# A change to a kernel

A Trainium2 kernel in raw Bass for eight cores. Each change is traced through the code before it is run; then its result is given, and at the end why.

## The inputs

The reference program's inputs, by name, type and shape, before any split over the cores:

~~~text
L0_attn_x: float32 [4, 1024, 256]
L0_attn_Wq: float32 [256, 256]
L0_attn_bq: float32 [256]
L0_attn_Wk: float32 [256, 256]
L0_attn_bk: float32 [256]
L0_attn_Wv: float32 [256, 256]
L0_attn_bv: float32 [256]
L0_attn_W1: float32 [256, 256]
L0_attn_b1: float32 [256]
L0_attn_W2: float32 [1024, 256]
L0_attn_b2: float32 [1024]
L0_attn_W3: float32 [256, 1024]
L0_attn_b3: float32 [256]
L0_ffn_Wq: float32 [256, 256]
L0_ffn_Wk: float32 [256, 256]
L0_ffn_Wv: float32 [256, 256]
L0_ffn_Wo: float32 [256, 256]
L0_ffn_g1: float32 [256]
L0_ffn_b1: float32 [256]
L0_ffn_g2: float32 [256]
L0_ffn_b2: float32 [256]
L0_ffn_Wg: float32 [256, 8]
L0_ffn_W1: float32 [8, 256, 128]
L0_ffn_W2: float32 [8, 128, 256]
~~~

## The kernel

This version passes the check below. Parts that the changes do not touch are left out, as marked.

~~~python
import math
from contextlib import ExitStack
import concourse.bass as bass
from concourse import mybir
ACT = mybir.ActivationFunctionType
ALU = mybir.AluOpType
AX = mybir.AxisListType
F32 = mybir.dt.float32
F32R = mybir.dt.float32r
BF16 = mybir.dt.bfloat16
U32 = mybir.dt.uint32
CORES = 8
P = 128
NB, S, D = 4, 1024, 256
HID = 1024
NH, DK = 16, 16
NE, EH = 8, 128
T = S // P
K = D // P
HALF = 512
C = S // HALF
TH = T // C
M2 = HID // P
LN_EPS = 1e-5
NORM_FLOOR = 1e-24
PARTS = 2
NPOS = 3
STACK = NPOS * DK
SHIFT_ROWS = 2
ROWS = 64
RING = 10
SLOTS = 4
VW = 32
QUARTER = HALF // 4
class LayerNorm:
    def __init__(self, sb, nc, name, mhalf, groups, once=None, twice=0):
# ... lines 37 to 43 left out
        self.stats_done = nc.alloc_semaphore(f"{name}_stats_done")
        self.moments_done = nc.alloc_semaphore(f"{name}_moments_done")
        self.spread_done = nc.alloc_semaphore(f"{name}_spread_done")
        self.rstd_ready = nc.alloc_semaphore(f"{name}_rstd_ready")
    def tile_stats(self, dve, t, src):
        dve.bn_stats(self.stats[:, t, :], src).then_inc(self.stats_done, 1)
    def moments(self, dve, g):
        some = self.groups[g]
        dve.wait_ge(self.stats_done, some.stop)
        for t in some:
            dve.bn_aggr(self.mean_var[:, t, :], self.stats[:, t, :]).then_inc(self.moments_done, 1)
        dve.wait_ge(self.moments_done, some.stop)
        tiles = slice(some.start, some.stop)
        for u in self.columns[g]:
            scale, add = ((1.0, LN_EPS), (1.0 + LN_EPS, LN_EPS * LN_EPS))[u]
            dve.tensor_scalar(self.spread[:, tiles, u], self.mean_var[:, tiles, 1], scale, add, ALU.mult, ALU.add)\
                .then_inc(self.spread_done, 1)
    def roots(self, pool, g):
        some, columns = self.groups[g], self.columns[g]
        tiles, factors = slice(some.start, some.stop), slice(columns[0], columns[-1] + 1)
        pool.wait_ge(self.spread_done, sum(len(c) for c in self.columns[:g + 1]))
        pool.tensor_tensor(self.rstd[:, tiles, factors], self.spread[:, tiles, factors],
                           self.mhalf[:, 0:len(some) * len(columns)].rearrange("p (t u) -> p t u", u=len(columns)),
                           ALU.pow).then_inc(self.rstd_ready, 1)
    def wait_roots(self, eng, g):
        eng.wait_ge(self.rstd_ready, g + 1)
    def normalise(self, dve, t, dst, src, factor=0):
        return dve.tensor_scalar(dst, src, self.mean_var[:, t, 0:1], self.rstd[:, t, factor:factor + 1],
                                 ALU.subtract, ALU.mult)
def three_products(pe, out, w, m, first, last):
    pe.matmul(out, w[0], m[0], start=first, stop=False)
    pe.matmul(out, w[0], m[1], start=False, stop=False)
    return pe.matmul(out, w[1], m[0], start=False, stop=last)
def build(nc, a, out):
    with ExitStack() as ctx:
        def sb(name, shape, dt=F32):
            return ctx.enter_context(nc.sbuf_tensor(name, shape, dt))
        size = {F32: 4, F32R: 4, BF16: 2}
        def region(*layers):
            held, buffers = [], []
            for layer in layers:
                held.append(sum(math.prod(shape[1:]) * size[dt] for _, shape, dt in layer))
            for layer in layers[:-1]:
                with ExitStack() as layer_ctx:
                    buffers += [layer_ctx.enter_context(nc.sbuf_tensor(*buffer)) for buffer in layer]
            buffers += [sb(*buffer) for buffer in layers[-1]]
            if held[-1] < max(held):
                sb(f"{layers[-1][0][0]}_room", [P, (max(held) - held[-1]) // 4])
            return buffers
        def weight_pair(name, shape):
            hi = sb(f"{name}_hi", shape, F32R)
            lo, raw = region([(f"{name}_lo", shape, F32R)], [(f"{name}_raw", shape, F32)])
            return (hi, lo), raw
        def flat(buffer):
            return buffer[:, :, :].rearrange("p a b -> p (a b)")
        def semaphore(name):
            return nc.alloc_semaphore(name)
        ident = sb("ident", [P, P])
# ... lines 102 to 152 left out
        negated = flat(squares)[0:SHIFT_ROWS * TH, 0:2 * P].bitcast(F32R).rearrange("r (u p) -> r u p", u=2)
# ... lines 154 to 158 left out
        banks = ctx.enter_context(nc.psum_tensor("banks", [P, 8, HALF], F32))
        X, Y = 0, 4
        maxima = sb("maxima", [P, 2, TH])
        shift_parts = sb("shift_parts", [P, 2, SHIFT_ROWS * TH], F32R)
# ... lines 163 to 177 left out
        loaded = {n: semaphore(f"{n}_loaded") for n in weights if n != "WqkT"}
        wqk_loaded = [semaphore(f"wqk_loaded{k}") for k in range(K)]
        turn = {n: i for i, n in enumerate(loaded)}
        first_hi_cut, first_cut = semaphore("wqk_hi_cut"), semaphore("wqk_cut")
        hi_cut, later_cut = (semaphore(f"weights_{n}") for n in ("hi_cut", "later_cut"))
        def load_weights(eng, n):
            eng.dma_start(weights[n][2][:, :, :], a[n].rearrange("(k p) n -> p k n", p=P))\
                .then_inc(loaded[n], 16)
        def cut_weights_hi(act, n):
            hi, lo, raw = weights[n]
            act.wait_ge(loaded[n], 16)
            act.activation(hi[:, :, :], raw[:, :, :], ACT.Copy).then_inc(hi_cut, 1)
        def cut_weights_lo(eng, n):
            hi, lo, raw = weights[n]
            eng.wait_ge(hi_cut, turn[n] + 1)
            eng.tensor_tensor(lo[:, :, :], raw[:, :, :], hi[:, :, :].bitcast(F32), ALU.subtract)\
                .then_inc(later_cut, 1)
        def wait_weights(pe, n):
            pe.wait_ge(later_cut, turn[n] + 1)
        ident_zeroed, ident_ready = semaphore("ident_zeroed"), semaphore("ident_ready")
        consts, ones_set = semaphore("consts_loaded"), semaphore("v_ones_set")
        rows_loaded, rows_spread, rows_copied = (semaphore(f"bias_rows_{n}") for n in ("loaded", "spread", "copied"))
# ... lines 200 to 207 left out
        x_loaded = [semaphore(f"x_loaded{g}") for g in range(PAIRS)]
        x_normed = semaphore("x_normed")
        xT_ready, xT_hi, xT_lo = (semaphore(f"xT_{n}") for n in ("ready", "hi", "lo"))
        qk_ready, qk_biased = semaphore("qk_ready"), semaphore("qk_biased")
        squared, floored, rnorm_ready = semaphore("squared"), semaphore("floored"), semaphore("rnorm_ready")
        q_scaled = semaphore("q_scaled")
        v_ready, v_hi, v_lo = semaphore("v_ready"), semaphore("v_hi"), semaphore("v_lo")
        fold_ready, fold_hi, fold_lo = semaphore("fold_ready"), semaphore("fold_hi"), semaphore("fold_lo")
        w1_rows_loaded, moved = semaphore("w1_rows_loaded"), semaphore("b1_moved_steps")
        qkT_ready, qkT_hi, qkT_lo = (semaphore(f"qkT_{n}") for n in ("ready", "hi", "lo"))
        tile_ready, f32_done = semaphore("tile_ready"), semaphore("f32_done")
        hi_done, lo_done = semaphore("hi_done"), semaphore("lo_done")
        o_ready, den_inverted, o_done = semaphore("o_ready"), semaphore("den_inverted"), semaphore("o_done")
        h3_ready, h3_biased, h3_normed = semaphore("h3_ready"), semaphore("h3_biased"), semaphore("h3_normed")
        x1_done = semaphore("x1_done")
        prepared, rows_zeroed = semaphore("buffers_prepared"), semaphore("last_rows_zeroed")
        wo_last_loaded, last_ready = semaphore("wo_last_loaded"), semaphore("last_heads_ready")
        wo_added, last_added = semaphore("wo_added"), semaphore("last_heads_added")
        last_scaled, last_part_added = semaphore("last_head_scaled"), semaphore("last_head_part_added")
        a_normed, z_done = semaphore("a_normed"), semaphore("z_done")
        unit_hi, rest_done, again_done = semaphore("unit_hi"), semaphore("rest_done"), semaphore("unit_again")
        unit_ready = semaphore("unit_ready")
        av_ready, av_copied, vh_ready = semaphore("av_ready"), semaphore("av_copied"), semaphore("vh_ready")
        q_loaded = [semaphore(f"q_loaded{n}") for n in range(SLOTS)]
        k_loaded = [semaphore(f"k_loaded{n}") for n in range(SLOTS)]
        shift_loaded = [semaphore(f"shift_loaded{n}") for n in range(SLOTS)]
        max_ready, max_read = semaphore("max_ready"), semaphore("max_read")
        shift_hi_done, shift_cut = semaphore("shift_hi_done"), semaphore("shift_cut")
        negated_done = semaphore("negated_done")
        st_ready, exp_done, pv_done = semaphore("st_ready"), semaphore("exp_done"), semaphore("pv_done")
        o_copied = semaphore("o_copied")
        inv_done = semaphore("inv_done")
        aoT_ready = semaphore("aoT_ready")
        aoT_hi, aoT_lo = semaphore("aoT_hi"), semaphore("aoT_lo")
        wo_ready, m_normed = semaphore("wo_ready"), semaphore("m_normed")
        xfT_ready, xf_done, xf_hi, xf_lo = (semaphore(f"xf_{n}") for n in ("ready", "done", "hi", "lo"))
        gate_ready, choose, gap_exp_done = semaphore("gate_ready"), semaphore("choose"), semaphore("gap_exp_done")
        up_ready, up_hi, up_lo = semaphore("up_ready"), semaphore("up_hi"), semaphore("up_lo")
        down_ready, y_summed, y_normed = semaphore("down_ready"), semaphore("y_summed"), semaphore("y_normed")
        part_scaled, part_added = semaphore("part_scaled"), semaphore("part_added")
        out_done, out_stored = semaphore("out_done"), semaphore("out_stored")
        CUT_P = [0, T]
        CUT_H1 = [2 * T, 2 * T + K + M2]
        CUT_H2 = [2 * T + K, 2 * T + 2 * K + M2]
        CUT_A = 2 * (T + K + M2)
        def bank_of(n):
            if n < 2 * T:
                return X + n % 4
            for c in range(C):
                if CUT_H1[c] <= n < CUT_H1[c] + K:
                    return Y + n - CUT_H1[c]
            return Y + (n - CUT_H2[0]) % 4 if n < CUT_H1[1] else X + (n - CUT_H2[1]) % 4
        AX_BANK = (X, Y + 2)
        UNITS = ((1, 0, 0, 2), (1, 1, 0, 3), (0, 0, 0, 0), (0, 1, 0, 1), (1, 0, 1, 2), (1, 1, 1, 3))
        EARLY_UNITS = 4
        AV_BANK = (4, 5, 0, 1)
        AGAIN_AT = (1, 2)
        def unit_block(n, at):
            which, m, c, _ = UNITS[n]
            return key_blocks[c][:, NPOS * m + at, :] if which else query_blocks[m][:, at, :]
        ST, ST_BANKS, PV = 4, 3, 7
        DIRECT = 2
        WO_BANK, LAST_BANK = 2, ((1, 6, 2, 0), (5, 3, 1, 6))
        GATE_BANK, UP_BANK, DOWN_BANK, FINAL_BANK = 6, (7, 0, 1), (2, 4), (7, 0, 1, 4)
        def last_out(n, t):
            return banks[:, LAST_BANK[n][t], 0:D]
        def max_bank_turns():
            yield from (("tile", 0, q) for q in range(TH))
            yield "maxima", 0
            yield from (("tile", 1, q) for q in range(TH))
            for j in range(NH - 2):
                yield "tile", j + 2, 0
                yield "maxima", j + 1
                yield "tile", j + 2, 1
                yield "tile", j + 2, 2
                if j > 0:
                    yield "head", j - 1
                yield "tile", j + 2, 3
            yield from (("maxima", NH - 1), ("head", NH - 3), ("head", NH - 2), ("head", NH - 1))
        TURNS = list(max_bank_turns())
        STEP = {turn: n + 1 for n, turn in enumerate(TURNS)}
        READ = {turn: n + 1 for n, turn in enumerate(t for t in TURNS if t[0] != "maxima")}
        LATE_BANK = {STEP["head", NH - 3]: 3, STEP["head", NH - 2]: 0, STEP["head", NH - 1]: 4}
        def max_bank(step):
            return LATE_BANK.get(step, 2 * ((step - 1) % 2))
        def wait_turn(eng, step):
            turn = TURNS[step - 1]
            if turn[0] == "maxima":
                eng.wait_ge(negated_done, turn[1] + 1)
            else:
                eng.wait_ge(max_read, READ[turn])
        def key_tile(s):
            return s // 2 + TH * (s % 2)
        def group_rows(g, many):
            return slice(ROWS * g, ROWS * g + many)
# ... lines 303 to 306 left out
        def _(sp):
            def load_keys(j, c):
                m, row, to = j // (NH // K), DK * (j % (NH // K)), ROWS * c
                sp.dma_start(k_stack[to:to + STACK, j % SLOTS, :].bitcast(F32),
                             key_blocks[c][row:row + DK, NPOS * m:NPOS * m + NPOS, :].bitcast(F32))\
                    .then_inc(k_loaded[j % SLOTS], 16)
            def load_queries(j):
                m, row = j // (NH // K), DK * (j % (NH // K))
                for g in range(2):
                    sp.dma_start(q_stack[ROWS * g:ROWS * g + STACK, j % SLOTS, :].bitcast(F32),
                                 query_blocks[m][row:row + DK, :, :].bitcast(F32)).then_inc(q_loaded[j % SLOTS], 16)
            def load_shift(j):
                sp.wait_ge(negated_done, j + 1)
                for g in range(2):
                    row = ROWS * g + STACK
                    sp.dma_start(q_stack[row:row + SHIFT_ROWS, j % SLOTS, :].bitcast(F32), negated[:, j % 2, :].bitcast(F32))\
                        .then_inc(shift_loaded[j % SLOTS], 16)
            def load_rows(g):
                two = slice(pairs[g].start, pairs[g].stop)
                sp.dma_start(x_in[:, two, :], xb[:, two, :]).then_inc(x_loaded[g], 16)
# ... lines 327 to 346 left out
            def wait_unit(n):
                sp.wait_ge(rest_done, n + 1)
                sp.wait_ge(again_done, n + 1)
# ... lines 350 to 382 left out
        def _(pool):
            pool.memset(mhalf[:, :], -0.5).then_inc(ident_zeroed, 1)
            pool.memset(ident[:, :], 0.0).then_inc(ident_zeroed, 1)
            pool.wait_ge(ident_zeroed, 2)
            pool.affine_select(out=ident[:, :], in_=ident[:, :], compare_op=ALU.not_equal, fill=1.0, base=0,
                               pattern=[[-1, P]], channel_multiplier=1).then_inc(ident_ready, 1)
            pool.memset(ones_line[:, :], 1.0).then_inc(ident_ready, 1)
# ... lines 390 to 421 left out
            cut_weights_lo(pool, "Uo")
            def cut_shift(j):
                parts = shift_parts[:, j % 2, :].rearrange("p (n t) -> p n t", n=SHIFT_ROWS)
                pool.wait_ge(max_read, READ["tile", j, TH - 1])
                if j >= 2:
                    pool.wait_ge(max_ready, STEP["maxima", j - 2])
                pool.tensor_copy(parts[:, 0, :], maxima[:, j % 2, :]).then_inc(shift_hi_done, 1)
                pool.wait_ge(shift_hi_done, j + 1)
                pool.tensor_tensor(parts[:, 1, :], maxima[:, j % 2, :], parts[:, 0, :].bitcast(F32), ALU.subtract)\
                    .then_inc(shift_cut, 1)
            def head_values(j):
                if j >= 2:
                    pool.wait_ge(pv_done, 4 * (j - 1))
                pool.tensor_copy(vh[:, j % 2, :, 0:DK], rows_v[:, :, DK * j:DK * j + DK]).then_inc(vh_ready, 1)
            pool.wait_ge(av_copied, T // 2)
            pool.wait_ge(prepared, 4)
            pool.memset(o_rows[:, :, D - DIRECT * DK:D], 0.0).then_inc(rows_zeroed, 1)
            for j in range(NH):
                cut_shift(j)
# ... lines 441 to 449 left out
            for e in range(NE - 1):
                pool.wait_ge(part_scaled, 2 * (e + 1))
                if e > 0:
                    pool.wait_ge(part_added, e)
                pool.tensor_tensor(y_rows[:, late, :], moe_part[:, e % 2, :, :], (y_rows if e else z)[:, late, :],
                                   ALU.add).then_inc(part_added, 1)
            for t in range(TH):
                ln_o.roots(pool, t)
        @block.scalar
        def _(act):
            def cut_hi(n, hi):
                act.wait_ge(f32_done, n + 1)
                act.activation(hi, f32[:, n % 2, :], ACT.Copy).then_inc(hi_done, 1)
            def make(n, bank, func, **kw):
                if n < CUT_A:
                    act.wait_ge(tile_ready, n + 1)
                if n >= 2:
                    act.wait_ge(lo_done, n - 1)
                act.activation(f32[:, n % 2, :], banks[:, bank, :], func, **kw).then_inc(f32_done, 1)
            def x_transposed_hi(c):
                for k in range(K):
                    act.wait_ge(xT_ready, K * c + k + 1)
                    act.activation(xT[0][:, k, HALF * c:HALF * c + HALF], banks[:, X + K * c + k, :], ACT.Copy)\
                        .then_inc(xT_hi, 1)
            def values_hi(n):
                act.wait_ge(v_ready, n + 1)
                act.activation(v[0][:, 2 * n:2 * n + 2, 0:D], banks[:, X + n, :].rearrange("p (u d) -> p u d", u=2),
                               ACT.Copy).then_inc(v_hi, 1)
            def qk_transposed_hi(tiles):
                for n in tiles:
                    which, c, k = 1 - n // (C * K), n // K % 2, n % K
                    act.wait_ge(qkT_ready, n + 1)
                    act.activation((qT, kT)[which][0][:, k, HALF * c:HALF * c + HALF], banks[:, Y + n % 4, :],
                                   ACT.Copy).then_inc(qkT_hi, 1)
            def scale_q(c):
                act.wait_ge(rnorm_ready, c + 1)
                for t in halves[c]:
                    act.activation(qk[:, t, 0:D], qk[:, t, 0:D], ACT.Copy, scale=rnorm[:, t, 0:1])\
                        .then_inc(q_scaled, 1)
            def probabilities(c, tiles):
                for kt in tiles:
                    n = CUT_P[c] + kt
                    make(n, bank_of(n), ACT.Exp, scale=rnorm[:, kt, 1:2])
                    cut_hi(n, wide[0][:, kt, :])
            def hidden_1(c):
                for m in range(K):
                    n = CUT_H1[c] + m
                    make(n, bank_of(n), ACT.Relu, bias=b1_moved[:, 1, m:m + 1])
                    cut_hi(n, h1T[0][:, m, :])
            def hidden_2(c):
                for m in range(M2):
                    n = CUT_H2[c] + m
                    make(n, bank_of(n), ACT.Relu, bias=b2_col[:, m:m + 1])
                    cut_hi(n, wide[0][:, m, :])
            act.dma_start(bias_line[:, :], a["bias_line"]).then_inc(rows_loaded, 16)
            act.wait_ge(rows_spread, 1)
            act.activation(bqk_row, banks[:, Y + 2, :], ACT.Copy).then_inc(rows_copied, 1)
            act.activation(bv_row, banks[:, Y + 3, 0:D], ACT.Copy).then_inc(rows_copied, 1)
            act.activation(b3_row[:, :], banks[:, Y + 3, D:2 * D], ACT.Copy).then_inc(rows_copied, 1)
            for k in range(K):
                act.wait_ge(wqk_loaded[k], 16)
                act.activation(wqk[0][:, k, :], wqk_raw[:, k, :], ACT.Copy).then_inc(first_hi_cut, 1)
            x_transposed_hi(0)
            cut_weights_hi(act, "Wv")
            cut_weights_hi(act, "W1T")
            x_transposed_hi(1)
            act.wait_ge(fold_ready, 1)
            act.activation(flat(wv[0]), banks[:, X, :], ACT.Copy).then_inc(fold_hi, 1)
            for t in range(T):
                act.wait_ge(qk_biased, t + 1)
# ... lines 520 to 546 left out
            def attention_input(c):
                for k in range(K):
                    n = CUT_A + K * c + k
                    act.wait_ge(tile_ready, n + 1)
                    make(n, AX_BANK[c] + k, ACT.Identity, bias=col["b1"][:, k:k + 1], scale=col["g1"][:, k:k + 1])
                    cut_hi(n, axT[0][:, k, HALF * c:HALF * c + HALF])
            def unit_first(n):
                which, m, c, bank = UNITS[n]
                act.wait_ge(unit_ready, n + 1)
                act.activation(unit_block(n, 0), banks[:, bank, :], ACT.Copy,
                               scale=1.0 if which else DK ** -0.5).then_inc(unit_hi, 1)
            def values_copied(n):
                act.wait_ge(av_ready, n + 1)
                act.activation(rows_v[:, 2 * n:2 * n + 2, :],
                               banks[:, AV_BANK[n], :].rearrange("p (u d) -> p u d", u=2), ACT.Copy)\
                    .then_inc(av_copied, 1)
            attention_input(0)
# ... lines 564 to 573 left out
            def exponential(j, s):
                n = T * j + s
                act.wait_ge(st_ready, n + 1)
                if n >= RING:
                    act.wait_ge(pv_done, (n - RING) // 2 + 1)
                act.activation(probs[:, n % RING, :], banks[:, ST + n % ST_BANKS, :], ACT.Exp).then_inc(exp_done, 1)
            def copy_shift(j):
                step = STEP["maxima", j]
                act.wait_ge(max_ready, step)
                if j >= 2:
                    act.wait_ge(shift_loaded[(j - 2) % SLOTS], 16 * 2 * ((j - 2) // SLOTS + 1))
                act.activation(negated[:, j % 2, :], banks[0:SHIFT_ROWS * TH, max_bank(step), 0:P], ACT.Copy,
                               scale=-1.0)\
                    .then_inc(negated_done, 1)
            def copy_o(j):
                act.wait_ge(pv_done, 4 * (j + 1))
                if j >= 2:
                    act.wait_ge(max_ready, STEP["head", j - 2])
                act.activation(o_out[:, j % 2, :], banks[:, PV, 0:QUARTER], ACT.Copy).then_inc(o_copied, 1)
            def attention_hi(k):
                act.wait_ge(aoT_ready, k + 1)
                act.activation(aoT[0][:, k, :], banks[:, k, :], ACT.Copy).then_inc(aoT_hi, 1)
            copy_shift(0)
            for j in range(NH):
                for kt in range(T):
                    exponential(j, kt)
                    if kt == 3 and j + 1 < NH:
                        copy_shift(j + 1)
                    if kt == 3 and j > 0:
                        copy_o(j - 1)
                    if (j, kt) in ((NH - 2, 4), (NH - 1, 1)):
                        attention_hi(j - (NH - 2))
            copy_o(NH - 1)
            act.wait_ge(max_read, READ["head", NH - 1])
            for t in (2, 3):
                act.wait_ge(last_ready, TH + t + 1)
                act.activation(moe_part[:, 0, t - 2, :], last_out(1, t), ACT.Copy, scale=inv_sum[:, 1, t:t + 1])\
                    .then_inc(last_scaled, 1)
            for k in range(K):
# ... lines 613 to 615 left out
            for k in range(K):
                act.wait_ge(xf_done, k + 1)
                act.activation(xfT[0][:, k, :], xf32[:, k, :], ACT.Copy).then_inc(xf_hi, 1)
            def expert_hi(e):
                act.wait_ge(up_ready, e + 1)
                act.activation(hidden[0][:, e, :], banks[:, UP_BANK[e % 3], :], ACT.Relu).then_inc(up_hi, 1)
            def expert_scaled(e):
                act.wait_ge(down_ready, 2 * (e + 1))
                if e >= 2:
                    act.wait_ge(part_added, e - 1)
                for u in range(2):
                    act.activation(moe_part[:, e % 2, u, :], banks[:, DOWN_BANK[e % 2] + 1, D * u:D * u + D], ACT.Copy,
                                   scale=cw[:, 2 + u, e:e + 1]).then_inc(part_scaled, 1)
            act.wait_ge(choose, 6)
# ... lines 630 to 638 left out
        def _(dve):
            def cut_lo(n, hi, lo):
                dve.wait_ge(hi_done, n + 1)
                dve.tensor_tensor(lo, f32[:, n % 2, :], hi.bitcast(F32), ALU.subtract).then_inc(lo_done, 1)
            def cut_many(first, tiles, dst):
                for m in tiles:
                    cut_lo(first + m, dst[0][:, m, :], dst[1][:, m, :])
            def attention_rows(c):
                for t in halves[c]:
                    bank = banks[:, (Y, X)[c] + t % 4, :]
                    dve.wait_ge(o_ready, t + 1)
                    dve.reciprocal(rden[:, t:t + 1], bank[:, D:D + 1]).then_inc(den_inverted, 1)
                    dve.wait_ge(den_inverted, t + 1)
                    dve.tensor_scalar(tok[:, t, :], bank[:, 0:D], rden[:, t:t + 1], None, ALU.mult)\
                        .then_inc(o_done, 1)
            def values_lo(n):
                two = slice(2 * n, 2 * n + 2)
                dve.wait_ge(v_hi, n + 1)
                dve.tensor_tensor(v[1][:, two, 0:D], banks[:, X + n, :].rearrange("p (u d) -> p u d", u=2), v[0][:, two, 0:D].bitcast(F32),
                                  ALU.subtract).then_inc(v_lo, 1)
            def floor_norms(c):
                half = slice(TH * c, TH * c + TH)
                dve.wait_ge(squared, 2 * TH * (c + 1))
                dve.tensor_scalar(ssq_floor[:, half, :], ssq[:, half, :], NORM_FLOOR, None, ALU.max)\
                    .then_inc(floored, 1)
            def qk_transposed_lo(n):
                which, c, k = 1 - n // (C * K), n // K % 2, n % K
                half = slice(HALF * c, HALF * c + HALF)
                dst = (qT, kT)[which]
                dve.wait_ge(qkT_hi, n + 1)
                dve.tensor_tensor(dst[1][:, k, half], banks[:, Y + n % 4, :], dst[0][:, k, half].bitcast(F32),
                                  ALU.subtract).then_inc(qkT_lo, 1)
            def mlp_rows(c, tiles):
                for t in tiles:
                    dve.wait_ge(h3_ready, t + 1)
                    dve.tensor_tensor(tok[:, t, :], banks[:, (X, Y)[c] + t % 4, 0:D], b3_row[:, :], ALU.add)\
                        .then_inc(h3_biased, 1)
                    dve.wait_ge(h3_biased, t + 1)
                    ln_out.tile_stats(dve, t, tok[:, t, :])
            def first_residual(g):
                ln_out.wait_roots(dve, g)
                for t in pairs[g]:
                    ln_out.normalise(dve, t, tok[:, t, :], tok[:, t, :]).then_inc(h3_normed, 1)
                for t in pairs[g]:
                    dve.wait_ge(h3_normed, t + 1)
                    dve.tensor_tensor(tok[:, t, :], tok[:, t, :], x_in[:, t, :], ALU.add).then_inc(x1_done, 1)
                for t in pairs[g]:
                    dve.wait_ge(x1_done, t + 1)
                    ln_z.tile_stats(dve, t, tok[:, t, :])
                ln_z.moments(dve, g)
            def attention_input(g):
                ln_z.wait_roots(dve, g)
                for t in pairs[g]:
                    ln_z.normalise(dve, t, a_rows[:, t, :], tok[:, t, :], 1).then_inc(a_normed, 1)
            def attention_input_lo(c):
                for k in range(K):
                    half = slice(HALF * c, HALF * c + HALF)
                    cut_lo(CUT_A + K * c + k, axT[0][:, k, half], axT[1][:, k, half])
            def unit_rest(n):
                which, m, c, bank = UNITS[n]
                dve.wait_ge(unit_hi, n + 1)
                dve.scalar_tensor_tensor(out=unit_block(n, 2 - which), in0=banks[:, bank, :],
                                         scalar=1.0 if which else DK ** -0.5, in1=unit_block(n, 0).bitcast(F32),
                                         op0=ALU.mult, op1=ALU.subtract).then_inc(rest_done, 1)
            def input_moments(g):
                dve.wait_ge(x_loaded[g], 16)
                for t in pairs[g]:
                    ln_in.tile_stats(dve, t, x_in[:, t, :])
                ln_in.moments(dve, g)
            def input_rows(g):
                ln_in.wait_roots(dve, g)
                for t in pairs[g]:
                    ln_in.normalise(dve, t, xn[:, t, :], x_in[:, t, :]).then_inc(x_normed, 1)
            def x_transposed_lo(c):
                half = slice(HALF * c, HALF * c + HALF)
                for k in range(K):
                    dve.wait_ge(xT_hi, K * c + k + 1)
                    dve.tensor_tensor(xT[1][:, k, half], banks[:, X + K * c + k, :], xT[0][:, k, half].bitcast(F32),
                                      ALU.subtract).then_inc(xT_lo, 1)
# ... lines 718 to 795 left out
            unit_rest(5)
            def tile_maximum(j, q):
                step = STEP["tile", j, q]
                dve.wait_ge(max_ready, step)
                if q == 0 and j >= 2:
                    dve.wait_ge(shift_cut, j - 1)
                dve.tensor_reduce(maxima[:, j % 2, q:q + 1], banks[:, max_bank(step):max_bank(step) + 2, :],
                                  AX.XY, ALU.max).then_inc(max_read, 1)
            def divide_head(j):
                step = STEP["head", j]
                turned = banks[:, max_bank(step), 0:P].rearrange("p (u r) -> p u r", u=TH)
                dve.wait_ge(max_ready, step)
                if j >= NH - DIRECT:
                    dve.reciprocal(inv_sum[:, j % 2, :], turned[:, :, DK]).then_inc(max_read, 1)
                    return
                dve.reciprocal(inv_sum[:, j % 2, :], turned[:, :, DK]).then_inc(inv_done, 1)
                dve.wait_ge(inv_done, j + 1)
                dve.tensor_tensor(o_rows[:, :, DK * j:DK * j + DK], turned[:, :, 0:DK],
                                  inv_sum[:, j % 2, :].unsqueeze(2).to_broadcast([P, TH, DK]), ALU.mult)\
                    .then_inc(max_read, 1)
            def attention_lo(k):
                dve.wait_ge(aoT_hi, k + 1)
                dve.tensor_tensor(aoT[1][:, k, :], banks[:, k, :], aoT[0][:, k, :].bitcast(F32), ALU.subtract)\
                    .then_inc(aoT_lo, 1)
            def add_wo(k, two):
                rows = z[:, 2 * two:2 * two + 2, :]
                dve.wait_ge(wo_ready, 2 * k + two + 1)
                if k > 0:
                    dve.wait_ge(wo_added, two + 1)
                dve.tensor_tensor(rows, banks[:, WO_BANK + two, :].rearrange("p (t d) -> p t d", t=2), rows, ALU.add)\
                    .then_inc(wo_added, 1)
            for q in range(TH):
                tile_maximum(0, q)
            for q in range(TH):
                tile_maximum(1, q)
            for j in range(NH - 2):
                tile_maximum(j + 2, 0)
                tile_maximum(j + 2, 1)
                tile_maximum(j + 2, 2)
                if j > 0:
                    divide_head(j - 1)
                tile_maximum(j + 2, 3)
            attention_lo(0)
            divide_head(NH - 3)
            dve.wait_ge(z_done, TH)
# ... lines 841 to 843 left out
            add_wo(1, 0)
            divide_head(NH - 2)
            def last_head_row(n, t):
                dve.wait_ge(max_read, READ["head", NH - DIRECT + n])
                dve.wait_ge(last_ready, TH * n + t + 1)
                dve.wait_ge(*((wo_added, K + t // 2 + 1), (last_added, t + 1))[n])
                dve.scalar_tensor_tensor(out=z[:, t, :], in0=last_out(n, t),
                                         scalar=inv_sum[:, n, t:t + 1], in1=z[:, t, :], op0=ALU.mult, op1=ALU.add)\
                    .then_inc(last_added, 1)
# ... lines 853 to 855 left out
            divide_head(NH - 1)
            for g, some in enumerate(own_pairs):
                for t in some:
                    if t < 2:
                        last_head_row(1, t)
                        dve.wait_ge(last_added, TH + t + 1)
                    else:
                        dve.wait_ge(last_part_added, 1)
                    ln_m.tile_stats(dve, t, z[:, t, :])
                ln_m.moments(dve, g)
            for g, some in enumerate(own_pairs):
                ln_m.wait_roots(dve, g)
                for t in some:
# ... lines 869 to 873 left out
            def after(step):
                dve.wait_ge(choose, step)
            def step(instruction):
                instruction.then_inc(choose, 1)
            def expert_lo(e):
                dve.wait_ge(up_hi, e + 1)
                dve.scalar_tensor_tensor(out=hidden[1][:, e, :], in0=banks[:, UP_BANK[e % 3], :], scalar=0.0,
                                         in1=hidden[0][:, e, :].bitcast(F32), op0=ALU.max, op1=ALU.subtract)\
                    .then_inc(up_lo, 1)
# ... lines 883 to 910 left out
            def expert_row(e, t, bank, column, ready):
                dve.wait_ge(down_ready, ready)
                if e > 0:
                    dve.wait_ge(y_summed, 2 * (e - 1) + min(t, 1) + 1)
                if t >= 2:
                    dve.wait_ge(part_added, e)
                dve.scalar_tensor_tensor(out=y_rows[:, t, :], in0=banks[:, bank, column:column + D],
                                         scalar=cw[:, t, e:e + 1], in1=(y_rows if e else z)[:, t, :],
                                         op0=ALU.mult, op1=ALU.add).then_inc(y_summed, 1)
# ... lines 920 to 926 left out
            def output_moments(t):
                expert_row(NE - 1, t, FINAL_BANK[t], 0, 2 * (NE - 1) + t + 1)
                dve.wait_ge(y_summed, 2 * (NE - 1) + t + 1)
                ln_o.tile_stats(dve, t, y_rows[:, t, :])
                ln_o.moments(dve, t)
            def output_rows(t):
                ln_o.wait_roots(dve, t)
                ln_o.normalise(dve, t, y_rows[:, t, :], y_rows[:, t, :]).then_inc(y_normed, 1)
                dve.wait_ge(y_normed, t + 1)
                dve.tensor_tensor(y_rows[:, t, :], y_rows[:, t, :], tok[:, t, :], ALU.add).then_inc(out_done, 1)
# ... lines 937 to 942 left out
        def _(pe):
            def values(n):
                for u in range(2):
                    t = 2 * n + u
                    pe.wait_ge(fold_lo, 1)
                    for k in range(K):
                        mm = three_products(pe, banks[:, X + n, D * u:D * u + D],
                                            [w[:, k, P * t:P * t + P] for w in xT], [m[:, k, :] for m in wv],
                                            k == 0, k == K - 1)
                mm.then_inc(v_ready, 1)
# ... lines 953 to 965 left out
            def fold_values():
                wait_weights(pe, "Wv")
                wait_weights(pe, "W1T")
                for m in range(K):
                    for k in range(K):
                        mm = three_products(pe, banks[:, X, D * m:D * m + D], [w[:, k, P * m:P * m + P] for w in wv],
                                            [o[:, k, :] for o in w1], k == 0, k == K - 1)
                mm.then_inc(fold_ready, 1)
# ... lines 974 to 1001 left out
            def transpose_o(c):
                pe.wait_ge(o_done, TH * (c + 1))
                for k in range(K):
                    if c == 1:
                        pe.wait_ge(f32_done, CUT_H2[0] + 4 + k + 1)
                    for q in range(TH):
                        mm = pe.transpose(banks[:, Y + k, P * q:P * q + P], tok[:, TH * c + q, P * k:P * k + P],
                                          ident[:, :])
                    mm.then_inc(tile_ready, 1)
# ... lines 1011 to 1039 left out
            WARM = (14, 2, 3, 8)
            pe.wait_ge(ident_ready, 1)
            def transpose_x(c, many):
                for q in range(TH):
                    t = TH * c + q
                    if q == 2:
                        keep_warm(Y, many)
                    pe.wait_ge(x_normed, t + 1)
                    for k in range(K):
                        mm = pe.transpose(banks[:, X + K * c + k, P * q:P * q + P], xn[:, t, P * k:P * k + P], ident[:, :])
                        if q == TH - 1:
                            mm.then_inc(xT_ready, 1)
            def keep_warm(bank, many):
                for _ in range(many):
                    pe.transpose(banks[:, bank, 0:P], ident[:, :], ident[:, :])
# ... lines 1055 to 1097 left out
            FILL_ROWS, FILL_LOADS, FILL_MAXIMA, FILL_TURN, FILL_TAIL = (8, 3), 8, 3, 5, (14, 3, 5)
            def fill(bank, many):
                for _ in range(many):
                    pe.matmul(banks[:, bank, :], uqk[0][:, 0, 0:P], uqk[0][:, 1, :], start=True, stop=True)
# ... lines 1102 to 1114 left out
            def project_unit(n):
                which, m, c, bank = UNITS[n]
                pe.wait_ge(lo_done, CUT_A + K * (c + 1))
                if n >= EARLY_UNITS:
                    pe.wait_ge(rest_done, n - EARLY_UNITS + 1)
                first = D * which + P * m
                for k in range(K):
                    mm = three_products(pe, banks[:, bank, :], [w[:, k, first:first + P] for w in uqk],
                                        [x[:, k, HALF * c:HALF * c + HALF] for x in axT], k == 0, k == K - 1)
                mm.then_inc(unit_ready, 1)
            def project_values(n):
                if AV_BANK[n] >= Y:
                    pe.wait_ge(h3_biased, TH + n + 1)
                else:
                    pe.wait_ge(rest_done, n + 1)
                for u in range(2):
# ... lines 1131 to 1150 left out
            def max_tile(j, q):
                step, slot = STEP["tile", j, q], j % SLOTS
                if q == 0:
                    pe.wait_ge(q_loaded[slot], 16 * 2 * (j // SLOTS + 1))
                    pe.wait_ge(k_loaded[slot], 16 * C * (j // SLOTS + 1))
                if step <= 2:
                    pe.wait_ge((av_copied, rest_done)[step - 1], (T // 2, len(UNITS))[step - 1])
                else:
                    wait_turn(pe, step - 2)
                for g in range(2):
                    rows = group_rows(g, STACK)
                    mm = pe.matmul(banks[:, max_bank(step) + g, :], q_stack[rows, slot, P * q:P * q + P],
                                   k_stack[rows, slot, :], start=True, stop=True)
                mm.then_inc(max_ready, 1)
            def transpose_maxima(j):
                step = STEP["maxima", j]
                wait_turn(pe, step - 2)
                pe.wait_ge(shift_cut, j + 1)
                pe.transpose(banks[0:SHIFT_ROWS * TH, max_bank(step), 0:P], shift_parts[:, j % 2, :].bitcast(F32), ident[:, :])\
                    .then_inc(max_ready, 1)
            def transposed_scores(j, s):
                n, slot, rows, column = T * j + s, j % SLOTS, group_rows(s % 2, STACK + SHIFT_ROWS), P * (s // 2)
                if s == 0:
                    pe.wait_ge(shift_loaded[slot], 16 * 2 * (j // SLOTS + 1))
                if n >= ST_BANKS:
                    pe.wait_ge(exp_done, n - ST_BANKS + 1)
                pe.matmul(banks[:, ST + n % ST_BANKS, :], k_stack[rows, slot, column:column + P], q_stack[rows, slot, :],
                          start=True, stop=True).then_inc(st_ready, 1)
            def weigh_values(j, s):
                pe.wait_ge(exp_done, T * j + s + 1)
                if s == 0:
                    pe.wait_ge(vh_ready, j + 1)
                    if j > 0:
                        pe.wait_ge(o_copied, j)
                for u in range(4):
                    mm = pe.matmul(banks[VW * u:VW * u + VW, PV, 0:QUARTER], vh[:, j % 2, key_tile(s), :],
                                   probs[:, (T * j + s) % RING, QUARTER * u:QUARTER * u + QUARTER],
                                   start=s == 0, stop=s == T - 1)
                if s % 2 == 1:
                    mm.then_inc(pv_done, 1)
            def transpose_head(j):
                step = STEP["head", j]
                pe.wait_ge(o_copied, j + 1)
                wait_turn(pe, step - 2)
                pe.transpose(banks[:, max_bank(step), 0:P], o_out[:, j % 2, :], ident[:, :]).then_inc(max_ready, 1)
            def last_head(n):
                pe.wait_ge(wo_last_loaded, 16 * TH)
                for u in range(TH):
                    if (n, u) == (0, 1):
                        pe.wait_ge(exp_done, NH * T - 2)
                    if (n, u) == (0, 2):
                        pe.wait_ge(wo_added, K + 1)
                    if (n, u) == (0, 3):
                        pe.wait_ge(max_read, READ["head", NH - DIRECT])
                    if n == 1 and u >= 2:
                        pe.wait_ge(last_added, u - 1)
                    pe.matmul(last_out(n, u), o_out[VW * u:VW * u + DK, n, :], wo_last[VW * u:VW * u + DK, n, 0:D],
                              start=True, stop=True).then_inc(last_ready, 1)
            def wo_rows(k, two):
                pe.wait_ge(aoT_lo, k + 1)
                if k > 0:
                    pe.wait_ge(wo_added, two + 1)
                for t in (2 * two, 2 * two + 1):
                    mm = three_products(pe, banks[:, WO_BANK + two, D * (t % 2):D * (t % 2) + D],
                                        [w[:, k, P * t:P * t + P] for w in aoT], [m[:, k, :] for m in uo],
                                        True, True)
                mm.then_inc(wo_ready, 1)
            def transpose_o_rows(k):
                for u in range(TH):
                    mm = pe.transpose(banks[:, k, P * u:P * u + P], o_rows[:, u, P * k:P * k + P], ident[:, :])
                mm.then_inc(aoT_ready, 1)
            fill(ST + 2, FILL_LOADS)
# ... lines 1223 to 1231 left out
            for j in range(NH):
                more = j + 2 < NH
                for i in range(T // 2):
                    transposed_scores(j, 2 * i)
                    transposed_scores(j, 2 * i + 1)
                    if i == 1 and j + 1 < NH:
                        transpose_maxima(j + 1)
                    if i == 3 and j > 0:
                        transpose_head(j - 1)
                    if more:
                        max_tile(j + 2, i)
                    for s in (2 * i - 4, 2 * i - 3):
                        if s >= 0:
                            weigh_values(j, s)
                        elif j > 0:
                            weigh_values(j - 1, T + s)
                    if (j, i) == (NH - 2, 2):
                        pe.wait_ge(negated_done, NH)
                        transpose_o_rows(0)
                    if (j, i) == (NH - 2, 3):
                        wait_weights(pe, "Uo")
                        wo_rows(0, 0)
                    if (j, i) == (NH - 1, 0):
                        pe.wait_ge(rows_zeroed, 1)
                        pe.wait_ge(max_read, READ["head", NH - 3])
                        transpose_o_rows(1)
                        wo_rows(0, 1)
                    if (j, i) == (NH - 1, 2):
# ... lines 1260 to 1268 left out
            last_head(1)
            fill(PV, FILL_TAIL[0])
            for q in range(TH):
                if q == 2:
                    fill(PV, FILL_TAIL[1])
                pe.wait_ge(m_normed, q + 1)
                for k in range(K):
                    mm = pe.transpose(banks[:, k, P * q:P * q + P], m_rows[:, q, P * k:P * k + P], ident[:, :])
                    if q == TH - 1:
                        mm.then_inc(xfT_ready, 1)
            fill(PV, FILL_TAIL[2])
            pe.wait_ge(xf_done, K)
            for t in range(TH):
# ... lines 1282 to 1285 left out
            def expert_up(e):
                if e >= 3:
                    pe.wait_ge(up_lo, e - 2)
                for k in range(K):
                    mm = three_products(pe, banks[:, UP_BANK[e % 3], :], [w[:, k, EH * e:EH * e + EH] for w in u1],
                                        [m[:, k, :] for m in xfT], k == 0, k == K - 1)
                mm.then_inc(up_ready, 1)
# ... lines 1293 to 1324 left out
def kernel(**inputs):
# ... lines 1326 to 1331 left out
    aps = {n: nc.dram_tensor(f"in_{n}", shape, F32, kind="ExternalInput").ap() for n, shape in shapes.items()}
    out = nc.dram_tensor("out", [HALF, D], F32, kind="ExternalOutput").ap()
    build(nc, aps, out)
    maps = []
    for core in range(CORES):
# ... lines 1337 to 1342 left out
~~~

## The check

Each version is built for the chip and then run in the instruction-level simulator with its race detector on. The run must end, and the outputs must be finite and agree with the reference within bounds. A version can fail by a data race, a semaphore race, a deadlock, NaN or inf, wrong values, a read of memory that it has not written, or a refusal by the build. The simulator fills memory that was never written with NaN and refuses most reads of bytes that still belong to an earlier tile. The race detector takes semaphore waits and drains, with what follows from them, as order. Queue order serves between TensorE's matmuls and transposes, except in the row-tile case below; on another engine it does not order a compute instruction's write after an earlier compute instruction's read, whatever the distance. It also counts as data races, when nothing orders them, two engines on one PSUM bank and 32-partition quadrant, reads included; two matmuls from different row tiles of one tiling mode into one bank and quadrant; and two Pool instructions in which different Q7 cores both read or both write the same 16 partitions, the cores being counted from each operand's start partition. A wait on an engine's compute instruction covers its earlier compute instructions. Most reads of SBUF or PSUM bytes last written under another tensor's name are refused, padding included.

## Change 1, to the kernel above

~~~diff
--- before.py
+++ after.py
@@ -233,7 +233,7 @@
         shift_loaded = [semaphore(f"shift_loaded{n}") for n in range(SLOTS)]
         max_ready, max_read = semaphore("max_ready"), semaphore("max_read")
         shift_hi_done, shift_cut = semaphore("shift_hi_done"), semaphore("shift_cut")
-        negated_done = semaphore("negated_done")
+        maxima_turned, negated_done = semaphore("maxima_turned"), semaphore("negated_done")
         st_ready, exp_done, pv_done = semaphore("st_ready"), semaphore("exp_done"), semaphore("pv_done")
         o_copied = semaphore("o_copied")
         inv_done = semaphore("inv_done")
@@ -272,30 +272,17 @@
         def last_out(n, t):
             return banks[:, LAST_BANK[n][t], 0:D]
         def max_bank_turns():
-            yield from (("tile", 0, q) for q in range(TH))
-            yield "maxima", 0
-            yield from (("tile", 1, q) for q in range(TH))
+            for j in range(2):
+                yield from (("tile", j, q) for q in range(TH))
             for j in range(NH - 2):
-                yield "tile", j + 2, 0
-                yield "maxima", j + 1
-                yield "tile", j + 2, 1
-                yield "tile", j + 2, 2
+                yield from (("tile", j + 2, q) for q in range(TH))
                 if j > 0:
                     yield "head", j - 1
-                yield "tile", j + 2, 3
-            yield from (("maxima", NH - 1), ("head", NH - 3), ("head", NH - 2), ("head", NH - 1))
-        TURNS = list(max_bank_turns())
-        STEP = {turn: n + 1 for n, turn in enumerate(TURNS)}
-        READ = {turn: n + 1 for n, turn in enumerate(t for t in TURNS if t[0] != "maxima")}
+            yield from (("head", j) for j in range(NH - 3, NH))
+        STEP = {turn: n + 1 for n, turn in enumerate(max_bank_turns())}
         LATE_BANK = {STEP["head", NH - 3]: 3, STEP["head", NH - 2]: 0, STEP["head", NH - 1]: 4}
         def max_bank(step):
             return LATE_BANK.get(step, 2 * ((step - 1) % 2))
-        def wait_turn(eng, step):
-            turn = TURNS[step - 1]
-            if turn[0] == "maxima":
-                eng.wait_ge(negated_done, turn[1] + 1)
-            else:
-                eng.wait_ge(max_read, READ[turn])
         def key_tile(s):
             return s // 2 + TH * (s % 2)
         def group_rows(g, many):
@@ -422,9 +409,9 @@
             cut_weights_lo(pool, "Uo")
             def cut_shift(j):
                 parts = shift_parts[:, j % 2, :].rearrange("p (n t) -> p n t", n=SHIFT_ROWS)
-                pool.wait_ge(max_read, READ["tile", j, TH - 1])
+                pool.wait_ge(max_read, STEP["tile", j, TH - 1])
                 if j >= 2:
-                    pool.wait_ge(max_ready, STEP["maxima", j - 2])
+                    pool.wait_ge(maxima_turned, j - 1)
                 pool.tensor_copy(parts[:, 0, :], maxima[:, j % 2, :]).then_inc(shift_hi_done, 1)
                 pool.wait_ge(shift_hi_done, j + 1)
                 pool.tensor_tensor(parts[:, 1, :], maxima[:, j % 2, :], parts[:, 0, :].bitcast(F32), ALU.subtract)\
@@ -578,11 +565,10 @@
                     act.wait_ge(pv_done, (n - RING) // 2 + 1)
                 act.activation(probs[:, n % RING, :], banks[:, ST + n % ST_BANKS, :], ACT.Exp).then_inc(exp_done, 1)
             def copy_shift(j):
-                step = STEP["maxima", j]
-                act.wait_ge(max_ready, step)
+                act.wait_ge(maxima_turned, j + 1)
                 if j >= 2:
                     act.wait_ge(shift_loaded[(j - 2) % SLOTS], 16 * 2 * ((j - 2) // SLOTS + 1))
-                act.activation(negated[:, j % 2, :], banks[0:SHIFT_ROWS * TH, max_bank(step), 0:P], ACT.Copy,
+                act.activation(negated[:, j % 2, :], banks[0:SHIFT_ROWS * TH, PV, QUARTER:QUARTER + P], ACT.Copy,
                                scale=-1.0)\
                     .then_inc(negated_done, 1)
             def copy_o(j):
@@ -604,7 +590,7 @@
                     if (j, kt) in ((NH - 2, 4), (NH - 1, 1)):
                         attention_hi(j - (NH - 2))
             copy_o(NH - 1)
-            act.wait_ge(max_read, READ["head", NH - 1])
+            act.wait_ge(max_read, STEP["head", NH - 1])
             for t in (2, 3):
                 act.wait_ge(last_ready, TH + t + 1)
                 act.activation(moe_part[:, 0, t - 2, :], last_out(1, t), ACT.Copy, scale=inv_sum[:, 1, t:t + 1])\
@@ -829,12 +815,10 @@
             for q in range(TH):
                 tile_maximum(1, q)
             for j in range(NH - 2):
-                tile_maximum(j + 2, 0)
-                tile_maximum(j + 2, 1)
-                tile_maximum(j + 2, 2)
+                for q in range(TH):
+                    tile_maximum(j + 2, q)
                 if j > 0:
                     divide_head(j - 1)
-                tile_maximum(j + 2, 3)
             attention_lo(0)
             divide_head(NH - 3)
             dve.wait_ge(z_done, TH)
@@ -844,7 +828,7 @@
             add_wo(1, 0)
             divide_head(NH - 2)
             def last_head_row(n, t):
-                dve.wait_ge(max_read, READ["head", NH - DIRECT + n])
+                dve.wait_ge(max_read, STEP["head", NH - DIRECT + n])
                 dve.wait_ge(last_ready, TH * n + t + 1)
                 dve.wait_ge(*((wo_added, K + t // 2 + 1), (last_added, t + 1))[n])
                 dve.scalar_tensor_tensor(out=z[:, t, :], in0=last_out(n, t),
@@ -1156,18 +1140,16 @@
                 if step <= 2:
                     pe.wait_ge((av_copied, rest_done)[step - 1], (T // 2, len(UNITS))[step - 1])
                 else:
-                    wait_turn(pe, step - 2)
+                    pe.wait_ge(max_read, step - 2)
                 for g in range(2):
                     rows = group_rows(g, STACK)
                     mm = pe.matmul(banks[:, max_bank(step) + g, :], q_stack[rows, slot, P * q:P * q + P],
                                    k_stack[rows, slot, :], start=True, stop=True)
                 mm.then_inc(max_ready, 1)
             def transpose_maxima(j):
-                step = STEP["maxima", j]
-                wait_turn(pe, step - 2)
                 pe.wait_ge(shift_cut, j + 1)
-                pe.transpose(banks[0:SHIFT_ROWS * TH, max_bank(step), 0:P], shift_parts[:, j % 2, :].bitcast(F32), ident[:, :])\
-                    .then_inc(max_ready, 1)
+                pe.transpose(banks[0:SHIFT_ROWS * TH, PV, QUARTER:QUARTER + P], shift_parts[:, j % 2, :].bitcast(F32),
+                             ident[:, :]).then_inc(maxima_turned, 1)
             def transposed_scores(j, s):
                 n, slot, rows, column = T * j + s, j % SLOTS, group_rows(s % 2, STACK + SHIFT_ROWS), P * (s // 2)
                 if s == 0:
@@ -1180,6 +1162,7 @@
                 pe.wait_ge(exp_done, T * j + s + 1)
                 if s == 0:
                     pe.wait_ge(vh_ready, j + 1)
+                    pe.wait_ge(negated_done, min(j + 2, NH))
                     if j > 0:
                         pe.wait_ge(o_copied, j)
                 for u in range(4):
@@ -1191,7 +1174,7 @@
             def transpose_head(j):
                 step = STEP["head", j]
                 pe.wait_ge(o_copied, j + 1)
-                wait_turn(pe, step - 2)
+                pe.wait_ge(max_read, step - 2)
                 pe.transpose(banks[:, max_bank(step), 0:P], o_out[:, j % 2, :], ident[:, :]).then_inc(max_ready, 1)
             def last_head(n):
                 pe.wait_ge(wo_last_loaded, 16 * TH)
@@ -1201,7 +1184,7 @@
                     if (n, u) == (0, 2):
                         pe.wait_ge(wo_added, K + 1)
                     if (n, u) == (0, 3):
-                        pe.wait_ge(max_read, READ["head", NH - DIRECT])
+                        pe.wait_ge(max_read, STEP["head", NH - DIRECT])
                     if n == 1 and u >= 2:
                         pe.wait_ge(last_added, u - 1)
                     pe.matmul(last_out(n, u), o_out[VW * u:VW * u + DK, n, :], wo_last[VW * u:VW * u + DK, n, 0:D],
@@ -1234,10 +1217,6 @@
                 for i in range(T // 2):
                     transposed_scores(j, 2 * i)
                     transposed_scores(j, 2 * i + 1)
-                    if i == 1 and j + 1 < NH:
-                        transpose_maxima(j + 1)
-                    if i == 3 and j > 0:
-                        transpose_head(j - 1)
                     if more:
                         max_tile(j + 2, i)
                     for s in (2 * i - 4, 2 * i - 3):
@@ -1245,15 +1224,19 @@
                             weigh_values(j, s)
                         elif j > 0:
                             weigh_values(j - 1, T + s)
+                    if i == 1 and j + 1 < NH:
+                        transpose_maxima(j + 1)
+                    if i == 3 and j > 0:
+                        transpose_head(j - 1)
                     if (j, i) == (NH - 2, 2):
-                        pe.wait_ge(negated_done, NH)
+                        pe.wait_ge(max_read, STEP["tile", NH - 1, TH - 1])
                         transpose_o_rows(0)
                     if (j, i) == (NH - 2, 3):
                         wait_weights(pe, "Uo")
                         wo_rows(0, 0)
                     if (j, i) == (NH - 1, 0):
                         pe.wait_ge(rows_zeroed, 1)
-                        pe.wait_ge(max_read, READ["head", NH - 3])
+                        pe.wait_ge(max_read, STEP["head", NH - 3])
                         transpose_o_rows(1)
                         wo_rows(0, 1)
                     if (j, i) == (NH - 1, 2):
~~~

### Trace

1. Hunks in diff order.
- New semaphore `maxima_turned`.
- `max_bank_turns` drops "maxima" turns and places `("head", j-1)` after all four tiles of head j+2. `TURNS`, `READ` and `wait_turn` go.
- `cut_shift` waits on STEP and on `maxima_turned >= j-1`.
- `copy_shift` waits `maxima_turned >= j+1` and reads PV (bank 7), columns 128 to 255, partitions 0 to 7.
- The ACT tail and `last_head_row` wait on STEP.
- The DVE loop runs four `tile_maximum`, then `divide_head(j-1)`.
- `max_tile` and `transpose_head` wait `max_read >= step-2`.
- `transpose_maxima` writes PV without a turn wait.
- `weigh_values` at s == 0 waits `negated_done >= min(j+2, NH)`.
- `last_head` waits on STEP.
- In the PE loop both transposes move after the weighing.
- At (NH-2, 2), `wait_ge(negated_done, NH)` becomes `wait_ge(max_read, STEP["tile", NH-1, TH-1])`.
- At (NH-1, 0), READ becomes STEP.

2. Step numbers. Tiles of head 0 are steps 1 to 4, of head 1 steps 5 to 8, of head 2 steps 9 to 12. For j=1: tiles of head 3 are 13 to 16, head 0 is 17. For j=2: 18 to 21, head 1 is 22. In general `STEP["head", j-1]` = 12+5j. For j=13: tiles of head 15 are 73 to 76 and head 12 is 77. Heads 13, 14 and 15 are 78, 79 and 80.

3. Do increments come in that order? PE in trip j issues `max_tile(j+2, 0)`, 1, 2, 3, then `transpose_head(j-1)` at i == 3, after `max_tile(j+2, 3)`. DVE reads in the same order, each step giving one `max_read`, also on the early return of `divide_head`. Thus `max_read >= n` means step n was read, and the wait on step-2 frees the same bank pair. The counts agree.

4. Could the maxima transpose break an open PV accumulation? By the Trainium skill's page on PSUM, a first-flag write clears `has_written` over the bank and the touched quadrants, here bank 7, quadrant 0. In trip j, i=0 issues `weigh_values(j-1, 4)` and 5; i=1 issues 6 and 7, the last with `stop`; only then comes `transpose_maxima(j+1)`. The next group opens at i=2 with s=0. For j=0 the transpose also precedes `weigh_values(0, 0)`. No group is open at either point.

5. Could ACT read PV while PE transposes into it? `copy_o(j-1)` needs `pv_done >= 4j`, which `weigh_values(j-1, 7)` gives just before the transpose. On ACT, however, `copy_shift(j+1)` stands before `copy_o(j-1)` at kt == 3 and waits `maxima_turned >= j+2`, so the transpose is complete first. The earlier reads are covered too: `weigh_values(j-1, 0)` waited `o_copied >= j-1` and `negated_done >= j+1`. For j=0, `transposed_scores(0, 0)` waits `shift_loaded`, whose DMA waited `negated_done >= 1`. Afterwards `weigh_values(j, 0)` waits `negated_done >= j+2` and `o_copied >= j`. At j=15 the first is min(17, 16)=16. PV is ordered among the printed accesses.

6. Is there a cycle? `copy_shift(j+1)` follows `exponential(j, 3)`; that needs scores 0 to 3, issued by i=1, and at most `pv_done` 4j-3, given by `weigh_values(j-1, 1)` in the previous trip. `transpose_maxima(j+1)` needs `shift_cut >= j+2`, which needs tile (j+1, 3) read, also issued in the previous trip. `transpose_head(j-1)` needs step-2 = tile (j+2, 2), read by DVE without needing PE's later work. No cycle appears. For shift_parts, `maxima_turned >= j-1` covers the transpose of j-2.

7. The replaced wait before `transpose_o_rows(0)`. It writes `banks[:, 0, P*u : P*u+P]`, bank 0 on all partitions, at (j, i) = (14, 2). Who last used bank 0? `max_bank(76)` = 2*(75%2) = 2, so tile (15, 3) fills banks 2 and 3. Tile (15, 2), step 75, fills 0 and 1. Step 77, head 12, is not in `LATE_BANK` (keys 78, 79, 80), so `max_bank(77)` = 2*(76%2) = 0. `transpose_head(12)`, issued at (13, 3), writes bank 0, columns 0 to 127.

8. Who reads it? `divide_head(12)` on DVE: 12 < NH-DIRECT = 14, so it runs a `reciprocal` from `turned[:, :, DK]` and a `tensor_tensor` from `turned[:, :, 0:DK]`, the latter giving `max_read` 77. The new PE wait is `max_read >= 76`, which tile (15, 3) satisfies. DVE issues `divide_head(12)` after that tile, so the wait does not include it.

9. Does another PE wait between (13, 3) and (14, 2) carry 77?
- `shift_cut >= 16` at (14, 1): `cut_shift(15)` waits step 76.
- `negated_done >= 16` in `weigh_values(14, 0)`: `copy_shift(15)` waits `maxima_turned` and a shift load of head 13, none from `divide_head(12)`.
- `o_copied >= 14`: `copy_o(13)` waits `max_ready` of head 11, a PE increment, not a DVE read.
- `exp_done`: exponentials wait on PE.
- `vh_ready >= 15`: `head_values(14)` waits `pv_done`; some Pool lines in that loop are left out.
- `inv_done` is waited only by DVE in the printed lines. `max_tile` no longer runs in trip 14.
- The waits at or above 77 come later, among them `transpose_head(14)`, which waits 77 at the end, and (15, 0), which waits 78.
Nothing printed closes it.

10. Did the old order cover this? There "head", 12 preceded "tile", 15, 3 in DVE order, so a wait reaching the last tile's maximum covered the division. Moving `divide_head(j-1)` behind the fourth tile removed that cover, and the new threshold is one short. Separate engines have no shared queue order, and the Trainium skill's PSUM page makes a TensorE write beside a VectorE read of one bank and quadrant a collision.

11. Other places. `transpose_head(13)` goes to bank 3 after `max_read >= 76`, which frees tile (15, 3). `transpose_o_rows(1)` waits 78, so bank 1 is free. Head 14 in bank 0 comes after 77, and `LATE_BANK` is otherwise unchanged. The prologue's `transpose_maxima(0)` and fills are left out (1223 to 1231) and not judged.

12. Weighing. The PV move is closed by the ACT order and the new `negated_done` wait. The bank 0 access is not: `transpose_o_rows(0)` overwrites the bank from which `divide_head(12)` may still read, with `max_read` 76 where 77 is needed. A detector that follows semaphore order should report this whatever the timing. Forecast: a data race on PSUM bank 0 between PE and DVE.

Verdict before the run: it fails with a data race (chance of passing: 6 in 100).

### Result

The version failed with a data race.

~~~text
PsumBankConflict: PSUM bank conflict (core 0): PE WRITE(banks) and the earlier DVE READ(banks) both use PSUM bank 0, partitions 0-31, and nothing orders them: the earlier instruction is DVE instruction #286 and engine PE is only synchronized with DVE instructions through #284.
Prior Instruction I-1861 : DVE TensorTensor wait:S[inv_done]>=13 out=[dt.float32@o_rows_set+192:[[1024, 128], [256, 4], [1, 16]]] in=[dt.float32@banks_set:[[4096, 128], [32, 4], [1, 16]], dt.float32@inv_sum_set:[[8, 128], [1, 4], [0, 16]]] op=AluOpType.mult  update:S[max_read]++1
Current Instruction I-4336 :  PE Matmult wait:S[max_read]>=76 out=[dt.float32@banks_set:[[4096, 128], [1, 128]]] in=[dt.float32@ident_set:[[128, 128], [1, 128]], dt.float32@o_rows_set:[[1024, 128], [1, 128]]] start_tensor_calc=True stop_tensor_calc=True is_transpose=True tile_size=(128, 128) tile_position=(0, 0) 
~~~

## Trying a fix

Steps 7 to 10 found this fault. The prior `TensorTensor`, DVE #286, waits `inv_done` 13, which marks head 12. `Matmult` I-4336 waits only `max_read` 76, reaching DVE #284. The patch raises that threshold to `STEP["head", NH - 4]`, 77, before bank 0 is rewritten.

~~~diff
--- before.py
+++ after.py
@@ -1230,5 +1230,5 @@
                         transpose_head(j - 1)
                     if (j, i) == (NH - 2, 2):
-                        pe.wait_ge(max_read, STEP["tile", NH - 1, TH - 1])
+                        pe.wait_ge(max_read, STEP["head", NH - 4])
                         transpose_o_rows(0)
                     if (j, i) == (NH - 2, 3):
~~~

The count 77 comes from the last read in `divide_head(12)`, so it covers both bank reads and every tile maximum before them. Its input is transposed at (13, 3), before PE waits at (14, 2), and the division needs no later PE work, so no cycle follows. The later waits on 77 and 78 already agree with the new order. The remaining risk is a second race in the tail, where some lines are left out. Chance of passing: 90 in 100.

The patched version passed the check.

The pass confirms that waiting for 77 closes the reported race and brings in no deadlock; the patched version was not run on a chip. The patch cures the fault. It gives up the possible overlap of PE's first row transposes with the division of head 12, which is the overlap that raced, and keeps the whole reordering. The printed lines show no other place to mend.

## Why change 1 failed

Two engines may not use one PSUM bank and quadrant unordered: the check's text says so, and so does the Trainium skill's PSUM page. Before the change, `negated_done >= NH` led back through `shift_cut` to the last tile's maximum, which DVE issued after the division. A chip would be exposed too: an overlap raises a collision, and the colliding reads mostly return wrong data. How often the timing would meet it was not run.

The trace in hindsight. The forecast was right. Steps 7 to 9 decided it: bank 0 for step 77, the wait at 76, and no other printed PE wait that carries 77. Step 3 is too general in one clause: `max_bank(80)` is 4 by `LATE_BANK` while step 78 used bank 3, so for step 80 the wait on step-2 does not free the bank that is written. Step 6 is too general in its naming of step-2 as tile (j+2, 2), which holds only up to j=13: `transpose_head(13)` waits for step 76, tile (15, 3), and `transpose_head(14)` for step 77, head 12. Neither of those reads needs later PE work, so its conclusion stands.

Step 9 left Pool's omitted lines open and step 11 the PE prologue. The report settles the first, since nothing there ordered PE behind the division. The patched version's pass settles the second for the simulator, along with the bank 7 ordering of steps 4 and 5 and the absence of a cycle in step 6. Step 10 rightly names what protected the old order.

To carry over. When a change reorders the reads behind a shared counting semaphore, recount for every wait on it, direct or through a chain, which reader of the target PSUM bank and quadrant is last, and whether that wait, or another one before the write, reaches that reader or a later compute instruction of its engine.
